# A change to a kernel

A Trainium2 kernel in raw Bass. Each change is traced through the code before it is run; then its result is given, and at the end why.

## The inputs

From the reference program:

~~~python
kernel_name = 'mk_decoder_preln_d1_seqx_r4_e86fe8'
~~~

The reference program's inputs, by name, type and shape:

~~~text
x: float32 [16, 256, 512]
fside_S2_0: float32 [256]
ctx_2048: float32 [16, 256, 512]
L0_attn_w_qkv: float32 [1536, 512]
L0_attn_w_proj: float32 [512, 512]
L0_xattn_k: float32 [32, 512]
L0_ffn_gate_w: float32 [512, 1536]
L0_ffn_up_w: float32 [512, 1536]
L0_ffn_down_w: float32 [1536, 512]
L0_ffn_gate_scale: float32 [1536]
L0_ffn_up_scale: float32 [1536]
L0_ffn_down_scale: float32 [512]
~~~

## The kernel

This version passes the check below. Parts that the changes do not touch are left out, as marked.

~~~python
from contextlib import ExitStack
import concourse.bass as bass
from concourse import mybir
F32 = mybir.dt.float32
F16 = mybir.dt.float16
BF16 = mybir.dt.bfloat16
I16 = mybir.dt.int16
I32 = mybir.dt.int32
ALU = mybir.AluOpType
ACT = mybir.ActivationFunctionType
AXIS = mybir.AxisListType
P = 128
# ... lines 13 to 22 left out
    def wait_ge(self, sem, value):
        if value > self.seen.get(sem, 0):
            self.eng.wait_ge(sem, value)
            self.seen[sem] = value
# ... lines 27 to 34 left out
class Banks:
    def __init__(self, tiles):
        self.tiles, self.n, self.freed, self.of = tiles, 0, [None] * len(tiles), {}
    def take(self, key, waits, released_by):
        i = self.n % len(self.tiles)
        self.n += 1
        if self.freed[i] is not None:
            waits.wait_ge(*self.freed[i])
        self.freed[i] = released_by
        self.of[key] = self.tiles[i]
        return self.tiles[i]
def decoder_kernel(nc, x, skip, ctx_in, w_qkv, w_proj, k_turned, w_gate, w_up, w_down,
                   gate_scale, up_scale, down_scale, x1_dram, wq8_dram, out):
    V, S, G, T, Y = nc.vector, nc.scalar, nc.gpsimd, nc.tensor, nc.sync
    B, N, C = x.shape
    HEADS, D = 16, C // 16
    CB = C // P
    NT = N // P
    M_HEADS, M_POS = k_turned.shape[0], N // k_turned.shape[0]
# ... lines 54 to 66 left out
    NX, NPACK, NP = 8, 3, 3
    HIGH_ON_ACT = (1, 2, 3, 4, 5, 6, 7)
    with ExitStack() as ctx:
# ... lines 70 to 73 left out
        def signal(name):
            return ctx.enter_context(nc.semaphore(name))
# ... lines 76 to 85 left out
        skips = sb(ctx, "skips", [P, M_HEADS, M_POS], F32)
        GROUP = 4
# ... lines 88 to 98 left out
        misc1 = Banks(misc_tiles + [pb(part1, "misc2", [P, 512], F32)])
# ... lines 100 to 137 left out
        GROUPS = M_HEADS // GROUP
        MT = B * M_POS
        L = C
        LB = L // P
# ... lines 142 to 144 left out
        misc2 = Banks(misc_tiles)
# ... lines 146 to 153 left out
        c_sb = q("c_sb", [P, L], F32)
        hankel = q("hankel", [P, L], F32)
        toep = [q(f"toep{i}", [P, L], F32) for i in range(2)]
        cT = [q(f"cT{i}", [P, LB, MT], F32) for i in range(2)]
        x_grp = [q(f"x_grp{i}", [P, GROUP, C], F32) for i in range(3)]
        v_sb = q("v_sb", [P, L], F32)
        planes = q("planes", [P, 2, L], I16)
        vT = q("vT", [P, LB, MT], F32)
# ... lines 162 to 171 left out
        oT = [q(f"oT{i}", [P, LB, MT], F32) for i in range(2)]
# ... lines 173 to 185 left out
        x1_head = x1_dram.rearrange("(b h i) c -> h b i c", h=M_HEADS, i=M_POS)
        out_head = out.rearrange("b (h i) c -> h b i c", h=M_HEADS)
        ctx_head = ctx_in.rearrange("b (h i) c -> h b i c", h=M_HEADS)
# ... lines 189 to 209 left out
        high_act, high_dve, low_done = signal("p_high_act"), signal("p_high_dve"), signal("p_low")
        pv_pe, pv_out = signal("pv_pe"), signal("pv_out")
        o_mult, omax_done, ostep_done, oscale_done = signal("o_mult"), signal("omax"), signal("ostep"), signal("oscale")
        o_sum, o_round, c2_done = signal("o_sum"), signal("o_round"), signal("c2")
        oqT_pe, oqT_done = signal("oqT_pe"), signal("oqT")
        proj_pe, x1_done = signal("proj_pe"), signal("x1")
        fw_in, fw_stored = signals("fw_in", 2), signal("fw_stored")
        fw_mask, fw_pow_done, fw_scaled, fw_added, fw_taken = (signal("fw_mask"), signal("fw_pow"), signal("fw_scaled"),
                                                               signal("fw_added"), signal("fw_taken"))
        m_xin, m_cin, m_tin = signals("m_xin", GROUP), signal("m_cin"), signal("m_tin")
# ... lines 220 to 226 stand in the diff
        m_own, m_sh, m_shc = signal("m_own"), signal("m_sh"), signal("m_shc")
        m_y, m_zm, m_z, m_o, m_x2 = signal("m_y"), signal("m_zm"), signal("m_z"), signal("m_o"), signal("m_x2")
        gate_up_in, down_in = signal("gate_up_in"), signal("down_in")
        d_in = signals("d_in", 2)
        d_pow_done, d_added, d_taken = signal("d_pow"), signal("d_added"), signal("d_taken")
        mx_done, mall_done, bound_done = signal("mx"), signal("mall"), signal("bound")
        f_var, f_rstd, f_shift, f_n, f_nh, f_nl = (signal("f_var"), signal("f_rstd"), signal("f_shift"),
                                                   signal("f_n"), signal("f_nh"), signal("f_nl"))
        f_turned = signal("f_turned")
        f_tr, f_T, f_gu, f_silu, f_fuse = signal("f_tr"), signal("f_T"), signal("f_gu"), signal("f_silu"), signal("f_fuse")
# ... lines 237 to 274 left out
        def high_done(n):
            b, p = divmod(n, PAIRS)
            if p in HIGH_ON_ACT:
                return high_act, b * len(HIGH_ON_ACT) + HIGH_ON_ACT.index(p) + 1
            other = [i for i in range(PAIRS) if i not in HIGH_ON_ACT]
            return high_dve, b * len(other) + other.index(p) + 1
# ... lines 281 to 310 left out
        HEAD_STEPS = 2 * LB
# ... lines 312 to 315 left out
        MIX_STEPS = M_HEADS * HEAD_STEPS
        ALL_STEPS = UNIT_AT + (GROUPS - 1) * GROUP_STEPS + UNIT_STEPS
        DOWN_ORDER = [(t, half) for j in range(0, GROUP, 2) for half in range(2) for t in (j, j + 1)]
        DOWN_END = [2 * IB + DOWN_ORDER.index((t, 1)) for t in range(GROUP)]
# ... lines 320 to 323 left out
                return (y_bank + gu_tiles + [shared_bank])[n % 6]
            return y_bank[n % 2]
        def n_shared(h, s):
            return SHARED_STEPS * (h - SHARED_FROM) + s + 1
        def row_of(h, s):
            return SHARED_ROWS[s // 2]
        SCALE_DOWN_AT = 20
        def groups(g, begin, steps):
            for gi in range(GROUPS):
                k = g - begin - gi * GROUP_STEPS
# ... lines 334 to 342 stand in the diff
            return 4 if h < GROUP else 3
        DOWN_AT, DOWN_PACE = 3, 3
        def turned(n):
            return 16 * 2 * GROUP * n
        def down_block(g, at):
            ib, k = divmod(g - DOWN_AT - at, DOWN_PACE)
            return ib if k == 0 and 0 <= ib < IB else None
        def on_gpsimd(h):
            return 1 <= h < GROUP
        def kv_counts(heads):
            more = sum(2 for h in range(heads) if on_gpsimd(h))
            return 2 * heads - more, 2 * heads + more
# ... lines 355 to 359 left out
        def tensor_program(tensor):
            w = Waits(tensor)
            def turn_weights(i):
                for ob in range(WB):
                    freed = (wT_act, 2 * i + ob // 2 + 1) if ob % 2 == 0 else (wT_dve, 2 * i + ob // 2 + 1)
                    w.wait_ge(const_done, C_BASE)
                    bank = misc1.take(("wT", i, ob), w, freed)[:].bitcast(BF16)
# ... lines 367 to 370 left out
            def weight_total(pieces, use):
                n = len(pieces)
                bank = misc1.take(("wtot", use), w, (wscale_done, use + 1))
# ... lines 374 to 376 left out
            def spread_c(b):
                bank = misc1.take(("cbc", b), w, (cbc_done, b + 1))
# ... lines 379 to 383 left out
            def turn_xq(b, j):
                w.wait_ge(xround_done, NT * (b + 1))
                bank = misc1.take(("xqT", b, j), w, (xqT_done, 2 * b + j + 1))
# ... lines 387 to 391 left out
            def multiply_qk(b, g2):
                qk, g0 = g2 // 2, (g2 % 2) * 2
                bank = misc1.take(("qk", b, g2), w, (qk_scaled, 4 * b + g2 + 1))
# ... lines 395 to 402 left out
            def multiply_v(b, t):
                bank = misc1.take(("v", b, t), w, (v_low, 2 * b + t + 1))
# ... lines 405 to 424 left out
            def turn_max(use):
                bank = misc1.take(("mT", use), w, (mT_low, use + 1))
# ... lines 427 to 468 left out
            def turn_oq(b, t):
                w.wait_ge(o_round, NT * b + t + 1)
                bank = misc1.take(("oqT", b, t), w, (oqT_done, 2 * b + t + 1))
# ... lines 472 to 474 left out
            def project_out(b, t):
                bank = misc1.take(("proj", b, t), w, (x1_done, out_count(b, t)))
# ... lines 477 to 482 left out
            def turn_c(h, banks):
                bank = banks.take(("cT", h), w, (m_cT, h + 1))
                w.wait_ge(m_cin, 16 * (h + 1))
                for lb in range(LB):
                    made = T.transpose(bank[:, lb * P:(lb + 1) * P], c_sb[:, lb * P:(lb + 1) * P], ident[:])
# ... lines 488 to 502 left out
            bank = misc1.take("tab", w, (tab_done, 1))
            w.wait_ge(rows_in, 32)
            T.transpose(bank[:, 0:2 * IB], rows_s[:], ident[0:2 * IB, 0:2 * IB]).then_inc(tab_pe, 1)
            for t in STEPS:
# ... lines 507 to 512 left out
                for b, k in batches(t, FINISH, 14):
                    if b < B - 2:
                        if k in OUT_TURN_AT:
                            turn_oq(b, OUT_TURN_AT.index(k))
                        if k in OUT_AT:
                            project_out(b, OUT_AT.index(k))
                    elif b == B - 2:
                        if k in NEXT_TURN_AT:
                            turn_oq(b, NEXT_TURN_AT.index(k))
# ... lines 522 to 529 left out
                for b, k in project_steps(t):
                    if k < 4:
                        multiply_qk(b, k)
                    elif k in V_AT:
                        multiply_v(b, V_AT.index(k))
# ... lines 535 to 545 left out
            misc2.freed[:] = misc1.freed[:2]
            w.wait_ge(*misc1.freed[2])
            w.wait_ge(max_done, B * PAIRS)
            def turn_v(h):
                bank = misc2.take(("vT", h), w, (m_vT, h + 1))
                w.wait_ge(m_v, h + 1)
                for lb in range(LB):
                    made = T.transpose(bank[:, lb * P:(lb + 1) * P], v_sb[:, lb * P:(lb + 1) * P], ident[:])
                made.then_inc(m_vtr, 1)
            def prepare(h, k):
                if k == 2 and 0 < h < C_TURNED_FROM:
                    turn_c(h, misc2)
                if k == 3 and h < V_TURNED_FROM:
# ... lines 559 to 572 left out
            def mix(h, s):
# ... lines 574 to 583 left out
                elif lb == 0:
                    made = T.matmul(to, tap(h, 0), keys_values(h, 0, half), start=True, stop=True)
                elif lb == 2:
                    w.wait_ge(m_own, 2 * (h - SHARED_FROM) + 1)
                    made = T.matmul(to, toep_own[:, 0, :], keys_values(h, 1, half), start=True, stop=True)
                elif lb == 1:
                    w.wait_ge(m_own, 2 * (h - SHARED_FROM) + 2)
                    made = T.matmul(to, toep_own[:, 2, :], keys_values(h, 2, half), start=True, stop=True)
                else:
                    T.matmul(to, toep_own[:, 1, :], keys_values(h, 0, half), start=True, stop=False)
# ... lines 594 to 600 stand in the diff
                made.then_inc(m_o, 1)
            def turn_fn(gi, cb):
                bank = misc2.take(("fT", gi, cb), w, (f_T, cb + 1))
                bb = bank[:].bitcast(F16).rearrange("p (s n) -> p s n", s=2)
                w.wait_ge(f_nh, GROUP * (gi + 1))
                w.wait_ge(f_nl, GROUP * (gi + 1))
                for part, src in ((0, fnh), (1, fnl)):
                    for t in range(GROUP):
                        made = T.transpose(bb[:, part, t * P:(t + 1) * P], src[:, t, cb * P:(cb + 1) * P], ident_h[:])
                made.then_inc(f_tr, 1)
            def gate_up(gi, ib, which):
# ... lines 612 to 617 left out
                bank = gu.take(("gu", gi, ib, which), w, freed)
# ... lines 619 to 623 left out
            def down(gi, t, second):
                w.wait_ge(d_taken, IB)
                n = IB * (gi + 1) if second else IB * gi + IB // 2 + 1
                if not second:
                    gu.take(("down", gi, t), w, (f_y, GROUP * gi + t + 1))
# ... lines 629 to 631 left out
                for ib in range(IB // 2 + 1, IB) if second else range(IB // 2 + 1):
                    for part, src in ((0, fuH[:, ib, :]), (1, fuL[ib])):
                        made = T.matmul(bank[:], src[:, t * P:(t + 1) * P], wd[:, ib, :],
                                        start=ib == 0 and part == 0, stop=ib == IB - 1 and part == 1)
                if second:
                    made.then_inc(f_down, 1)
            gu.freed[:] = [(m_zm, 2 * LB * GROUP)] * 3
            for k in range(PREPARE_STEPS):
                prepare(0, k)
            part1_done(w)
            for g in range(ALL_STEPS):
                h, s = divmod(g, HEAD_STEPS)
                if g < MIX_STEPS:
# ... lines 645 to 651 stand in the diff
                        turn_fn(gi, 2 * (k - 5))
                        turn_fn(gi, 2 * (k - 5) + 1)
                for gi, u in groups(g, UNIT_AT, UNITS):
                    if u < 2 * IB:
                        gate_up(gi, u // 2, u % 2)
                    else:
                        t, second = DOWN_ORDER[u - 2 * IB]
                        down(gi, t, second == 1)
                if h < M_HEADS - 1:
                    prepare(h + 1, s)
        def vector_program(vector):
            w = Waits(vector)
            chain = Chain(w, vec_step)
            def stats_in(b):
                xs, sm = x_sb[b % NX], small[b % 4]
# ... lines 667 to 670 left out
                for t in range(NT):
                    chain.wait()
                    chain.step(V.bn_stats(stats[:, t, :], xs[:, t, :]))
# ... lines 674 to 687 left out
            def magnitude(i):
                w.wait_ge(wraw_in[i], 16)
                V.tensor_reduce(out=wsums[:, i:i + 1], in_=wraw[i][:], op=ALU.add, axis=AXIS.XY,
                                apply_absolute_value=True).then_inc(wsum_done, 1)
            def weight_scale(n, at, use):
                w.wait_ge(wtot_pe, use + 1)
                bank = misc1.of["wtot", use]
                chain.step(V.tensor_reduce(out=ws[:, at:at + 1], in_=bank[:, 0:n], op=ALU.add, axis=AXIS.X))
# ... lines 696 to 699 left out
            def ternary(i):
# ... lines 701 to 706 left out
                dst, o_first = (wqkvT, i * C) if i < 3 else (wprojT, 0)
                for ob in range(1, WB, 2):
                    w.wait_ge(wtr_pe, WB * i + ob + 1)
                    src = misc1.of["wT", i, ob][:].bitcast(BF16)[:, 0:CB * P].rearrange("p (c o) -> p c o", c=CB)
                    V.tensor_copy(dst[:, :, o_first + ob * P:o_first + (ob + 1) * P], src).then_inc(wT_dve, 1)
# ... lines 712 to 758 left out
            def finish(b, k):
# ... lines 760 to 762 left out
                if k == 0:
# ... lines 764 to 766 left out
                    chain.step(V.tensor_tensor(raw[:, 0, :, 0:D], raw[:, 0, :, 0:D], raw[:, 0, :, VW:VW + D], ALU.add))
# ... lines 768 to 786 left out
            def add_out(b, t):
                xs, c2 = x_sb[b % NX], osmalls[b % 2][:, NT * 3:NT * 4]
                w.wait_ge(proj_pe, out_count(b, t))
                V.scalar_tensor_tensor(out=xs[:, t, :], in0=misc1.of["proj", b, t][:], scalar=c2[:, t:t + 1],
                                       in1=xs[:, t, :], op0=ALU.mult, op1=ALU.add).then_inc(x1_done, 1)
            def finish_last():
# ... lines 793 to 798 left out
                chain.step(V.tensor_tensor(raw[:, 0, :, 0:D], raw[:, 0, :, 0:D], raw[:, 0, :, VW:VW + D], ALU.add))
# ... lines 800 to 867 left out
            for t in STEPS:
# ... lines 869 to 880 left out
                for b, k in project_steps(t):
                    if 1 <= k < 5:
                        scale_qk(b, k - 1)
                    if k in V_SPLIT_AT:
                        split_v(b, V_SPLIT_AT.index(k))
# ... lines 886 to 902 left out
            def prepare(h, k):
                xs, sm = x_grp[h // GROUP % 3][:, h % GROUP, :], mstat[h % 2]
                mean, var, rstd, shift = (sm[:, 6 + j:7 + j] for j in range(4))
                if k == 0:
# ... lines 907 to 911 left out
                    chain.step(V.bn_stats(sm[:, 0:6], xs))
# ... lines 913 to 915 left out
                    V.tensor_scalar(rstd, var, EPS, None, ALU.add).then_inc(m_var, 1)
# ... lines 917 to 920 left out
                if k in (4, 5) and not on_gpsimd(h):
                    lb = k - 4
                    w.wait_ge(m_cT, h + 1)
                    w.wait_ge(m_vT, h + 1)
                    if h >= 2:
                        w.wait_ge(m_y, 2 * LB * (h - 1))
                    V.tensor_tensor(
                        kv[LB * (h % 2) + lb][:],
                        vT[:, lb, :].rearrange("p (b i) -> p b i", b=B).unsqueeze(2).broadcast_to([P, B, M_POS, M_POS]),
                        cT[h % 2][:, lb, :].rearrange("p (b j) -> p b j", b=B).unsqueeze(3).broadcast_to([P, B, M_POS, M_POS]),
                        ALU.mult).then_inc(m_kv, 1)
            def sum_skip(h):
# ... lines 933 to 935 left out
                V.tensor_reduce(out=g_skip[:], in_=kv_skip[:], op=ALU.add, axis=AXIS.X).then_inc(m_g, 1)
            def weigh_sum(n):
# ... lines 938 to 941 left out
                w.wait_ge(m_cT, h + 1)
                bank = row_bank(n)
                y = bank[:].rearrange("p (b j i) -> p b j i", b=HB, i=M_POS)
                weight = cT[h % 2][:, lb, own].rearrange("p (b i) -> p b i", b=HB).unsqueeze(2).broadcast_to([P, HB, M_POS, M_POS])
                if h >= SHARED_FROM and lb > 0:
                    for step, part in enumerate({1: (1, 2), 2: (0, 1), 3: (0, 2)}[lb]):
                        w.wait_ge(m_shc, n_shared(h, 2 * part + half))
                        op = ALU.subtract if lb == 1 and step == 0 else ALU.add
                        chain.step(V.tensor_tensor(bank[:], shared[2 * part + half][:], bank[:], op))
                        chain.wait()
                w.wait_ge(m_z, n)
# ... lines 953 to 964 stand in the diff
                w.wait_ge(f_silu, n + 1)
                w.wait_ge(f_gu, 2 * n + 2)
                w.wait_ge(bound_done, 1)
                if n >= 2:
                    w.wait_ge(f_fl, n - 1)
                V.scalar_tensor_tensor(out=fu[n % 2][:], in0=gu.of["gu", gi, ib, 1][:], scalar=us[:, ib:ib + 1],
                                       in1=sil[n % 2][:], op0=ALU.mult, op1=ALU.mult).then_inc(f_fuse, 1)
            def norm(gi, k):
                xg, sm = x_grp[gi % 3], fstat[gi % 2]
                mv = sm[:, 6:6 + 2 * GROUP]
                rstd, shift = sm[:, 6 + 2 * GROUP:6 + 3 * GROUP], sm[:, 6 + 3 * GROUP:6 + 4 * GROUP]
                if k in (0, 1):
# ... lines 977 to 983 stand in the diff
                        chain.step(V.bn_aggr(mv[:, 2 * t:2 * t + 2], sm[:, 0:6]))
                    if k == 1:
                        chain.wait()
                        V.tensor_scalar(rstd, mv[:, 1::2], EPS, None, ALU.add).then_inc(f_var, 1)
                elif k == 2:
                    w.wait_ge(f_rstd, gi + 1)
                    V.scalar_tensor_tensor(out=shift, in0=mv[:, 0::2], scalar=-1.0, in1=rstd, op0=ALU.mult,
                                           op1=ALU.mult).then_inc(f_shift, 1)
            def unit(gi, u):
                if 2 <= u <= 2 * IB and u % 2 == 0:
                    fuse(gi, u // 2 - 1)
                if u - 1 in DOWN_END:
                    t = DOWN_END.index(u - 1)
# ... lines 997 to 1030 left out
            for k in range(PREPARE_STEPS):
                prepare(0, k)
                if k == 0:
                    w.wait_ge(c2_done, B + 1)
                    add_out(B - 1, 1)
                if k == 1:
                    fuse_bound()
            part1_done(w)
            for g in range(ALL_STEPS):
                h, s = divmod(g, HEAD_STEPS)
                if 0 < g <= MIX_STEPS:
# ... lines 1042 to 1048 stand in the diff
                for gi, k in groups(g, GROUP_NORM_AT, NORM_STEPS):
                    norm(gi, k)
                if h < M_HEADS - 1:
                    prepare(h + 1, s)
                if (ib := down_block(g, 0)) is not None:
                    down_weights(ib)
                if g == SCALE_DOWN_AT:
                    scale_down()
        def scalar_program(scalar):
            w = Waits(scalar)
            def moments(b):
                sm = small[b % 4]
                w.wait_ge(stats_done, b + 1)
                S.activation(sm[:, 4:6], sm[:, 1:2 * NT:2], ACT.Copy, bias=EPS)
                S.activation(sm[:, 14:16], sm[:, 0:2 * NT:2], ACT.Copy, scale=-1.0).then_inc(var_done, 1)
            def step_in(b):
                sm = small[b % 4]
                w.wait_ge(xmax_done, b + 1)
                S.activation(sm[:, 12:14], sm[:, 8:10], ACT.Copy, scale=1.0 / 127.0).then_inc(c_done, 1)
            def normalise(b):
                xs, sm = x_sb[b % NX], small[b % 4]
# ... lines 1070 to 1072 left out
                for t in range(NT):
                    made = S.activation(xn[:, t, 0:C], xs[:, t, :], ACT.Identity, bias=sm[:, 6 + t:7 + t], scale=sm[:, 4 + t:5 + t])
                made.then_inc(xn_done, 1)
            def round_in(b, t):
# ... lines 1077 to 1080 left out
                S.activation(xn[:, t, 0:C], xn[:, t, 0:C], ACT.Copy, bias=ROUND, scale=sm[:, 10 + t:11 + t]).then_inc(xround_done, 1)
            def diagonal(b):
# ... lines 1083 to 1087 left out
                for t in range(NT):
                    made = S.activation(diag[:, t, :], ident[:], ACT.Copy, scale=sm[:, 12 + t:13 + t])
                made.then_inc(diag_done, 1)
            def copy_c(b):
# ... lines 1092 to 1094 left out
                S.activation(cbc[b % 2][:], misc1.of["cbc", b][:, 0:N], ACT.Copy).then_inc(cbc_done, 1)
            def copy_xqT(b, j):
# ... lines 1097 to 1099 left out
                src = misc1.of["xqT", b, j][:].rearrange("p (c n) -> p c n", c=2)
                S.activation(xqT[b % 3][:, 2 * j:2 * j + 2, :], src, ACT.Copy, bias=-ROUND).then_inc(xqT_done, 1)
            def round_weights(i):
# ... lines 1103 to 1105 left out
                S.activation(wraw[i][:], wraw[i][:], ACT.Copy, bias=ROUND, scale=ws[:, 2 * use + 1:2 * use + 2]).then_inc(wround_done, 1)
            def copy_weights(i):
                dst, o_first = (wqkvT, i * C) if i < 3 else (wprojT, 0)
                for ob in range(0, WB, 2):
                    w.wait_ge(wtr_pe, WB * i + ob + 1)
                    src = misc1.of["wT", i, ob][:].bitcast(BF16)[:, 0:CB * P].rearrange("p (c o) -> p c o", c=CB)
                    S.activation(dst[:, :, o_first + ob * P:o_first + (ob + 1) * P], src, ACT.Copy).then_inc(wT_act, 1)
            def high_qk(b, g2):
# ... lines 1114 to 1117 left out
                S.activation(qkhl[b % 2][:, qk, 0, g0:g0 + 2, :], qkt[n % 3][:], ACT.Copy).then_inc(qk_high, 1)
            def high_max(use):
# ... lines 1120 to 1123 left out
                S.activation(nmT[use % 2][0:32, :], misc1.of["mT", use][0:32, 0:N], ACT.Copy).then_inc(mT_high, 1)
# ... lines 1125 to 1130 left out
            def high_part(n):
# ... lines 1132 to 1134 left out
                S.activation(pH[n % NP][:], pT[n % NP][:], ACT.Copy).then_inc(high_act, 1)
            def weighed(n):
# ... lines 1137 to 1141 left out
                S.activation(oraw[b % 2][:, :, 2 * p:2 * p + 2, :], acc, ACT.Copy).then_inc(pv_out, 1)
            def finish(b, k):
                osmall = osmalls[b % 2]
                am, step, inv, c2 = (osmall[:, NT * j:NT * (j + 1)] for j in range(4))
                if k == 3:
# ... lines 1147 to 1149 left out
                    S.activation(step, am, ACT.Copy, scale=1.0 / 127.0).then_inc(ostep_done, 1)
                for t in range(NT):
                    if k == OUT_ROUND_AT[t]:
                        w.wait_ge(oscale_done, b + 1)
                        S.activation(o_sb[:, t, 0:C], o_sb[:, t, 0:C], ACT.Copy, bias=ROUND, scale=inv[:, t:t + 1]).then_inc(o_round, 1)
                if k == OUT_ROUND_AT[1]:
# ... lines 1156 to 1158 left out
                    S.activation(c2, step, ACT.Copy, scale=ws[:, 5:6]).then_inc(c2_done, 1)
                copy_at = NEXT_COPY_AT if b == B - 2 else OUT_COPY_AT
                if k in copy_at:
                    copy_oqT(b, copy_at.index(k))
            def copy_oqT(b, t):
# ... lines 1164 to 1166 left out
                src = misc1.of["oqT", b, t][:].rearrange("p (c n) -> p c n", c=CB)
                S.activation(oqT[:, :, t * P:(t + 1) * P], src, ACT.Copy, bias=-ROUND).then_inc(oqT_done, 1)
            def finish_last():
# ... lines 1170 to 1174 left out
                for t in range(NT):
                    w.wait_ge(omax_done, b + t + 1)
                    S.activation(step[:, t:t + 1], am[:, t:t + 1], ACT.Copy, scale=1.0 / 127.0).then_inc(ostep_done, 1)
                    w.wait_ge(oscale_done, b + t + 1)
                    S.activation(o_sb[:, t, 0:C], o_sb[:, t, 0:C], ACT.Copy, bias=ROUND, scale=inv[:, t:t + 1]).then_inc(o_round, 1)
# ... lines 1180 to 1184 left out
                    S.activation(c2[:, t:t + 1], step[:, t:t + 1], ACT.Copy, scale=ws[:, 5:6]).then_inc(c2_done, 1)
                copy_oqT(b, 1)
            def scale_piece(n):
                w.wait_ge(fw_pow_done, n + 1)
                S.activation(fw_pow[n % 2][:], fw_pow[n % 2][:], ACT.Copy, scale=FP8_STEP).then_inc(fw_scaled, 1)
            def turn_taps(h):
# ... lines 1191 to 1193 left out
                S.activation(toep[h % 2][:], hankel[:, ::-1], ACT.Copy).then_inc(m_toep, 1)
            def copy_cT(h, banks):
# ... lines 1196 to 1199 left out
                S.activation(cT[h % 2][:].rearrange("p a b -> p (a b)"), banks.of["cT", h][:], ACT.Copy).then_inc(m_cT, 1)
# ... lines 1201 to 1270 left out
                    turn_taps(0)
                    copy_cT(0, misc1)
            scored(w)
            def prepare(h, k):
                if k == 0 and h > 0:
                    turn_taps(h)
                if k == (2 if h < V_TURNED_FROM else 1):
                    xs, sm = x_grp[h // GROUP % 3][:, h % GROUP, :], mstat[h % 2]
                    w.wait_ge(m_shift, h + 1)
                    if h < V_TURNED_FROM:
# ... lines 1281 to 1286 stand in the diff
                        split_v(h)
                    if h >= C_TURNED_FROM:
                        join_c(h)
                    elif h > 0:
                        copy_cT(h, misc2)
                if k == 3 and h >= V_TURNED_FROM:
                    join_v(h)
                elif k == 3:
                    w.wait_ge(m_vtr, h + 1)
                    if h > 0:
# ... lines 1297 to 1324 stand in the diff
                    w.wait_ge(m_zm, 2 * LB * (h - 1) + (4 if s // 2 == 1 else 6) + s % 2 + 1)
                S.activation(shared[s][:], shared_bank[:], ACT.Copy).then_inc(m_shc, 1)
            def silu(gi, ib):
                n = IB * gi + ib
                w.wait_ge(f_gu, 2 * n + 1)
                w.wait_ge(tab_done, 1)
                if n >= 2:
                    w.wait_ge(f_fuse, n - 1)
                S.activation(sil[n % 2][:], gu.of["gu", gi, ib, 0][:], ACT.Silu, scale=gs[:, ib:ib + 1]).then_inc(f_silu, 1)
            def high_fu(gi, ib):
# ... lines 1335 to 1338 left out
                S.activation(fuH[:, ib, :], fu[n % 2][:], ACT.Copy).then_inc(f_fh, 1)
            def norm(gi, k):
                sm = fstat[gi % 2]
                rstd, shift = sm[:, 6 + 2 * GROUP:6 + 3 * GROUP], sm[:, 6 + 3 * GROUP:6 + 4 * GROUP]
                if k in (2, 3):
                    for t in (2 * (k - 2), 2 * (k - 2) + 1):
# ... lines 1345 to 1348 left out
                        S.activation(fn[n % 2][:], x_grp[gi % 3][:, t, :], ACT.Identity, bias=shift[:, t:t + 1],
# ... lines 1350 to 1353 left out
                        S.activation(fnh[:, t, :], fn[n % 2][:], ACT.Copy).then_inc(f_nh, 1)
                elif k in (5, 6) and gi == GROUPS - 1:
                    for cb in (2 * (k - 5), 2 * (k - 5) + 1):
# ... lines 1357 to 1359 left out
                        src = misc2.of["fT", gi, cb][:].bitcast(F16).rearrange("p (s n) -> p s n", s=2)
                        S.activation(fT[:, cb, :, :], src, ACT.Copy).then_inc(f_T, 1)
# ... lines 1362 to 1369 left out
            for k in range(PREPARE_STEPS):
                prepare(0, k)
            part1_done(w)
            for g in range(ALL_STEPS):
                h, s = divmod(g, HEAD_STEPS)
                if SHARED_FROM <= h < M_HEADS and s < SHARED_STEPS:
                    copy_shared(h, s)
                for gi, u in groups(g, UNIT_AT, UNITS):
                    unit(gi, u)
                for gi, k in groups(g, GROUP_NORM_AT, NORM_STEPS):
# ... lines 1380 to 1385 stand in the diff
            w = Waits(gpsimd)
            chain = Chain(w, pool_step)
            G.memset(ident[:], 0.0).then_inc(const_done, 1)
            w.wait_ge(const_done, 1)
            G.affine_select(out=ident[:], in_=ident[:], compare_op=ALU.not_equal, fill=1.0, base=0,
                            pattern=[[-1, P]], channel_multiplier=1).then_inc(const_done, 1)
            G.memset(ones[:], 1.0).then_inc(const_done, 1)
            G.memset(minus_half[:], -0.5).then_inc(const_done, 1)
            G.memset(xn[:, :, C], EPS).then_inc(const_done, 1)
            w.wait_ge(const_done, C_IDENT)
# ... lines 1396 to 1432 left out
            def sum_parts(b):
                raw = oraw[b % 2]
                w.wait_ge(pv_out, PAIRS * (b + 1))
                G.tensor_tensor(raw[:, 1, :, 0:D], raw[:, 1, :, 0:D], raw[:, 1, :, VW:VW + D], ALU.add).then_inc(o_sum, 1)
            def add_piece(n):
                w.wait_ge(fw_scaled, n + 1)
                G.tensor_tensor(fw_raw[n % 2][:], fw_raw[n % 2][:], fw_pow[n % 2][:], ALU.add).then_inc(fw_added, 1)
# ... lines 1440 to 1473 left out
            def prepare(h, k):
# ... lines 1475 to 1480 left out
                if k == 6 and h >= SHARED_FROM:
# ... lines 1482 to 1484 left out
                    G.tensor_tensor(kv_sum[:], block(h, 0), block(h, 1), ALU.add).then_inc(m_kvs, 1)
# ... lines 1486 to 1489 left out
            def make_kv(h, lb):
                w.wait_ge(m_cT, h + 1)
                w.wait_ge(m_vT, h + 1)
                if h >= 2:
                    w.wait_ge(m_y, 2 * LB * (h - 1))
                G.tensor_tensor(
                    block(h, lb),
                    vT[:, lb, :].rearrange("p (b i) -> p b i", b=B).unsqueeze(2).broadcast_to([P, B, M_POS, M_POS]),
                    cT[h % 2][:, lb, :].rearrange("p (b j) -> p b j", b=B).unsqueeze(3).broadcast_to([P, B, M_POS, M_POS]),
                    ALU.mult).then_inc(m_kvp, 1)
            def make_own(h):
# ... lines 1501 to 1503 left out
                chain.step(G.tensor_tensor(toep_own[:, 0:2, :], taps[:, 0:2, :], taps[:, 2:3, :].broadcast_to([P, 2, P]), ALU.add))
                chain.wait()
                G.tensor_tensor(toep_own[:, 0:2, :], taps[:, 1::2, :], toep_own[:, 0:2, :], ALU.subtract).then_inc(m_own, 1)
            def within(h, s):
                if s == 0 and h >= SHARED_FROM:
# ... lines 1509 to 1513 left out
                    G.tensor_tensor(kv12[:], block(h, 1), block(h, 2), ALU.add).then_inc(m_kvs, 1)
                if s == 1:
                    make_kv(h, 3)
                if s == 2 and h >= SHARED_FROM:
                    w.wait_ge(m_sh, n_shared(h, 1))
                    G.tensor_tensor(kv_sum[:], block(h, 0), block(h, 2), ALU.add).then_inc(m_kvs, 1)
                if s == 3:
                    if h >= SHARED_FROM:
                        taps = toep[h % 2][:].rearrange("p (d c) -> p d c", d=LB)
                        G.tensor_tensor(toep_own[:, 2, :], taps[:, 0, :], taps[:, 1, :], ALU.add).then_inc(m_own, 1)
# ... lines 1524 to 1527 left out
                    if h > 0:
                        w.wait_ge(m_g, h)
                    G.tensor_tensor(kv_skip[:], diagonal, skips[:, h:h + 1, :].broadcast_to([P, LB * B, M_POS]),
                                    ALU.mult).then_inc(m_kvk, 1)
            def spread_skip(h):
                w.wait_ge(m_g, h + 1)
                if h > 0:
                    w.wait_ge(m_oc, h)
                G.tensor_tensor(c_skip[:].rearrange("p l (b j) -> p (l b) j", b=B), cT[h % 2][:].rearrange("p l (b j) -> p (l b) j", b=B),
                                g_skip[:].unsqueeze(2).broadcast_to([P, LB * B, M_POS]), ALU.mult).then_inc(m_ck, 1)
            def add_skip(h):
# ... lines 1539 to 1544 stand in the diff
                if ib >= IB - 4:
                    w.wait_ge(d_taken, IB)
                G.tensor_tensor(fuL[ib][:], fu[n % 2][:], fuH[:, ib, :], ALU.subtract).then_inc(f_fl, 1)
            def norm(gi, k):
                if k == 1:
                    rstd = fstat[gi % 2][:, 6 + 2 * GROUP:6 + 3 * GROUP]
                    w.wait_ge(f_var, gi + 1)
                    G.tensor_tensor(rstd, rstd, minus_half[:, 0:GROUP], ALU.pow).then_inc(f_rstd, 1)
                elif k in (3, 4):
                    for t in (2 * (k - 3), 2 * (k - 3) + 1):
                        n = GROUP * gi + t
# ... lines 1556 to 1559 left out
            def unit(gi, u):
# ... lines 1561 to 1564 left out
                if u - 2 in DOWN_END:
                    t = DOWN_END.index(u - 2)
                    n = GROUP * gi + t
                    w.wait_ge(f_y, n + 1)
                    G.tensor_tensor(yo[n % 2][:], yo[n % 2][:], x_grp[gi % 3][:, t, :], ALU.add).then_inc(f_out, 1)
            def down_weights(ib):
                raw, pw = d_raw[ib % 2], d_pow[ib % 2]
                w.wait_ge(d_pow_done, ib + 1)
                G.tensor_tensor(raw[:], raw[:], pw[:], ALU.add).then_inc(d_added, 1)
# ... lines 1574 to 1578 left out
            for g in range(ALL_STEPS):
                h, s = divmod(g, HEAD_STEPS)
                if h < M_HEADS:
                    within(h, s)
                if g == MIX_STEPS or (s == 1 and 1 <= h < M_HEADS):
                    add_skip(h - 1)
                if s == 7 and h < M_HEADS:
                    spread_skip(h)
                for gi, u in groups(g, UNIT_AT, UNIT_STEPS):
                    unit(gi, u)
                for gi, k in groups(g, GROUP_NORM_AT, NORM_STEPS):
# ... lines 1590 to 1595 stand in the diff
            w = Waits(sync)
            def load_x(b):
                if b >= NX:
                    w.wait_ge(x1_out[b % NX], 16 * (b // NX))
                Y.dma_start(x_sb[b % NX][:], x[b].rearrange("(t p) c -> p t c", p=P)).then_inc(x_in[b % 4], 16)
            def pack_qk(b):
                pack = packs[b % NPACK]
                hl = qkhl[b % 2][:].rearrange("p q l g n -> p (q l) g n")
                w.wait_ge(qk_high, 4 * (b + 1))
                w.wait_ge(qk_low, 4 * (b + 1))
                if b >= NPACK:
                    w.wait_ge(st_pe, PAIRS * (b - NPACK + 1))
                for r in range(R):
                    for j in range(4):
                        q_part, k_part = j // 2, j % 2
                        Y.dma_start(pack[j * D:(j + 1) * D, :, r, :, :],
                                    hl[r * D:(r + 1) * D, q_part:3 + k_part:2 + k_part - q_part, :, :]).then_inc(packed[b % NPACK], 16)
            def store_half(b, t):
                w.wait_ge(x1_done, out_count(b, t))
                Y.dma_start(x1_dram[b * N + t * P:b * N + (t + 1) * P, :], x_sb[b % NX][:, t, :]).then_inc(x1_last[t], 16)
            def store_x1(b):
                w.wait_ge(x1_done, 2 * (b + 1))
                Y.dma_start(x1_dram[b * N:(b + 1) * N, :].rearrange("(t p) c -> p t c", p=P),
                            x_sb[b % NX][:]).then_inc(x1_out[b % NX], 16)
            def load_piece(n):
# ... lines 1621 to 1627 left out
                Y.dma_start(fw_raw[n % 2][:], (w_gate, w_up)[m][cb * P:(cb + 1) * P, o * PIECE:(o + 1) * PIECE]).then_inc(fw_in[n % 2], 16)
            def store_piece(n):
                m, at = divmod(n, PIECES // 2)
                w.wait_ge(fw_taken, n + 1)
                Y.dma_start(wq8[m, at], fw_out[:]).then_inc(fw_stored, 16)
            def load_ctx(h):
                if h <= C_TURNED_FROM:
                    w.wait_ge(m_ctr, h)
                else:
                    w.wait_ge(m_cT, h)
                Y.dma_start(c_sb[:], ctx_head[h]).then_inc(m_cin, 16)
            def load_taps(h):
                w.wait_ge(m_toep, h)
                turned = bass.AP(tensor=k_turned.tensor, offset=h * k_turned.shape[1], ap=[[1, P], [1, L]])
                Y.dma_start(hankel[:], turned).then_inc(m_tin, 16)
            load_x(0)
            qkv_view = w_qkv.rearrange("(g t p) c -> g p t c", p=P, t=WB)
            for i in range(3):
                Y.dma_start(wraw[i][:], qkv_view[i]).then_inc(wraw_in[i], 16)
            load_x(1)
            Y.dma_start(wraw[3][:], w_proj.rearrange("(g t p) c -> g p t c", p=P, t=WB)[0]).then_inc(wraw_in[3], 16)
# ... lines 1649 to 1673 left out
            def load_first(h):
                x1_stored_but_two(w)
                Y.dma_start(x_grp[0][0:(B - 2) * M_POS, h, :], x1_head[h, 0:B - 2]).then_inc(m_xin[h], 16)
            def load_rows(b, h):
                w.wait_ge(x1_done, out_count(b, 0))
                Y.dma_start(x_grp[0][b * M_POS:(b + 1) * M_POS, h, :],
                            x_sb[b % NX][h * M_POS:(h + 1) * M_POS, 0, :]).then_inc(m_xrows[h], 16)
            def load_x1(h):
# ... lines 1682 to 1685 left out
                Y.dma_start(x_grp[gi % 3][:, h % GROUP, :], x1_head[h]).then_inc(m_xin[h % GROUP], 16)
# ... lines 1687 to 1690 left out
            def gate_up_load(k):
                m, cb = divmod(k, CB)
                n = INNER // PIECE
                Y.dma_start((wg, wu)[m][:, cb, :].rearrange("p (n c) -> p n c", c=PIECE),
                            wq8[m, cb * n:(cb + 1) * n].rearrange("n p c -> p n c")).then_inc(gate_up_in, 16)
            def down_load(ib):
                if ib >= 2:
                    w.wait_ge(d_taken, ib - 1)
                Y.dma_start(d_raw[ib % 2][:], w_down[ib * P:(ib + 1) * P, :]).then_inc(d_in[ib % 2], 16)
            def turn_fn(gi, t):
                w.wait_ge(f_nl, GROUP * gi + t + 1)
                if gi > 0:
                    w.wait_ge(f_gu, 2 * IB * gi)
# ... lines 1704 to 1716 stand in the diff
                Y.dma_start(out_head[n], yo[n % 2][:]).then_inc(f_stored[n % 2], 16)
            for h in range(2):
                load_first(h)
            for b in (B - 2, B - 1):
                for h in range(2):
                    load_rows(b, h)
            for t in range(NT):
                for b in (B - 2, B - 1):
                    store_half(b, t)
            load_taps(1)
            load_ctx(1)
            part1_done(w)
            Y.dma_start(down_bc[:], down_scale.rearrange("(o c) -> o c", o=1).broadcast_to([P, C])).then_inc(down_in, 16)
            for g in range(ALL_STEPS):
                h, s = divmod(g, HEAD_STEPS)
                if s == 4 and h + 2 < M_HEADS:
                    prepare(h + 2)
                if s == 7 and C_TURNED_FROM <= h + 2 < M_HEADS:
# ... lines 1735 to 1740 stand in the diff
                    down_load(0)
                    down_load(1)
                if (ib := down_block(g, 1)) is not None and ib + 2 < IB:
                    down_load(ib + 2)
                for gi, k in groups(g, GROUP_NORM_AT, NORM_STEPS):
                    if k in (3, 4) and gi < GROUPS - 1:
                        turn_fn(gi, 2 * (k - 3))
                        turn_fn(gi, 2 * (k - 3) + 1)
                for gi, u in groups(g, UNIT_AT, UNIT_STEPS):
                    if u - 3 in DOWN_END:
                        store_out(gi, DOWN_END.index(u - 3))
            for i in range(2):
                w.wait_ge(f_stored[i], 16 * (M_HEADS // 2))
# ... lines 1754 to 1781 left out
~~~

## The check

Each version is built for the chip and then run in the instruction-level simulator with its race detector on. The run must end, and the outputs must be finite and agree with the reference within bounds. A version can fail by a data race, a semaphore race, a deadlock, NaN or inf, wrong values, a read of memory that it has not written, or a refusal by the build. The simulator fills memory that was never written with NaN and refuses most reads of bytes that still belong to an earlier tile.

## Change 1, to the kernel above

~~~diff
--- before.py
+++ after.py
@@ -220,7 +220,7 @@
         m_xrows = signals("m_xrows", 2)
         m_toep, m_var, m_rstd, m_shift, m_v = (signal("m_toep"), signal("m_var"), signal("m_rstd"),
                                                signal("m_shift"), signal("m_v"))
-        m_csplit, m_cturned, m_vsplit, m_vturned = signal("m_csplit"), signal("m_cturned"), signal("m_vsplit"), signal("m_vturned")
+        m_split, m_turned, m_ojoin, m_xsum = signal("m_split"), signal("m_turned"), signal("m_ojoin"), signal("m_xsum")
         m_ctr, m_cT, m_vtr, m_vT = signal("m_ctr"), signal("m_cT"), signal("m_vtr"), signal("m_vT")
         m_kvk, m_g, m_ck, m_oc, skips_in = signal("m_kvk"), signal("m_g"), signal("m_ck"), signal("m_oc"), signal("skips_in")
         m_kv, m_kvp, m_kvs = signal("m_kv"), signal("m_kvp"), signal("m_kvs")
@@ -334,9 +334,20 @@
                 if 0 <= k < steps:
                     yield gi, k
         C_TURNED_FROM, V_TURNED_FROM = 2, 5
-        def planes_read(w, heads):
-            if heads > V_TURNED_FROM:
-                w.wait_ge(m_vturned, 16 * (heads - V_TURNED_FROM))
+        O_TURNED_FROM = GROUP
+        def by_transfer(h):
+            return O_TURNED_FROM <= h < M_HEADS and h % GROUP != GROUP - 1
+        def n_transfer(heads):
+            return sum(by_transfer(h) for h in range(heads))
+        def outputs_read(h):
+            return (m_ojoin, n_transfer(h + 1)) if by_transfer(h) else (m_o, h + 1 - n_transfer(h + 1))
+        def outputs_added(h):
+            return (m_xsum, n_transfer(h + 1)) if by_transfer(h) else (m_x2, h + 1 - n_transfer(h + 1))
+        PLANES = [use for h in range(M_HEADS) for use, there in
+                  ((("v", h + 1), V_TURNED_FROM <= h + 1 < M_HEADS), (("o", h - 1), by_transfer(h - 1)),
+                   (("c", h + 2), C_TURNED_FROM <= h + 2 < M_HEADS)) if there]
+        def n_planes(what, h):
+            return PLANES.index((what, h)) + 1
         def words(tile):
             return tile.bitcast(I16).rearrange("p (n s) -> p n s", s=2)
         def back_at(h):
@@ -594,7 +605,7 @@
                     made = T.matmul(to, tap(h, 0), keys_values(h, 3, half), start=False, stop=True)
                 made.then_inc(m_y, 1)
             def turn_back(h):
-                bank = misc2.take(("o", h), w, (m_x2, h + 1))
+                bank = misc2.take(("o", h), w, outputs_added(h))
                 w.wait_ge(m_oc, h + 1)
                 for lb in range(LB):
                     made = T.transpose(bank[:, lb * P:(lb + 1) * P], oT[h % 2][:, lb, :], ident[:])
@@ -645,7 +656,7 @@
                     mix(h, s)
                     if h >= SHARED_FROM and s < SHARED_STEPS:
                         mix_shared(h, s)
-                if g == MIX_STEPS or (1 <= h < M_HEADS and s == back_at(h)):
+                if g == MIX_STEPS or (1 <= h < M_HEADS and s == back_at(h) and not by_transfer(h - 1)):
                     turn_back(h - 1)
                 for gi, k in groups(g, GROUP_NORM_AT, NORM_STEPS):
                     if k in (5, 6) and gi == GROUPS - 1:
@@ -953,12 +964,12 @@
                 V.tensor_tensor(z[:], y, weight, ALU.mult).then_inc(m_zm, 1)
                 w.wait_ge(m_zm, n + 1)
                 if h >= 2:
-                    w.wait_ge(m_o, h - 1)
+                    w.wait_ge(*outputs_read(h - 2))
                 V.tensor_reduce(out=oT[h % 2][:, lb, own].rearrange("p (b j) -> p b j", b=HB),
                                 in_=z[:], op=ALU.add, axis=AXIS.X).then_inc(m_z, 1)
             def add_mixed(h):
                 xs = x_grp[h // GROUP % 3][:, h % GROUP, :]
-                w.wait_ge(m_o, h + 1)
+                w.wait_ge(m_o, h + 1 - n_transfer(h + 1))
                 V.tensor_tensor(xs, misc2.of["o", h][:], xs, ALU.add).then_inc(m_x2, 1)
             def fuse(gi, ib):
                 n = IB * gi + ib
@@ -977,7 +988,7 @@
                     if gi >= 2:
                         w.wait_ge(f_n, GROUP * (gi - 1))
                     for t in (2 * k, 2 * k + 1):
-                        w.wait_ge(m_x2, GROUP * gi + t + 1)
+                        w.wait_ge(*outputs_added(GROUP * gi + t))
                         chain.wait()
                         chain.step(V.bn_stats(sm[:, 0:6], xg[:, t, :]))
                         chain.wait()
@@ -1042,7 +1053,7 @@
                     weigh_sum(g - 1)
                 if s == 6 and h < M_HEADS:
                     sum_skip(h)
-                if g == MIX_STEPS or (1 <= h < M_HEADS and s == back_at(h) + (h % GROUP > 0)):
+                if g == MIX_STEPS or (1 <= h < M_HEADS and s == back_at(h) + (h % GROUP > 0) and not by_transfer(h - 1)):
                     add_mixed(h - 1)
                 for gi, u in groups(g, UNIT_AT, UNIT_STEPS):
                     unit(gi, u)
@@ -1281,6 +1292,8 @@
                         w.wait_ge(m_vtr, h)
                     else:
                         w.wait_ge(m_vT, h)
+                    if n_transfer(h - 2) > 0:
+                        w.wait_ge(m_xsum, n_transfer(h - 2))
                     S.activation(v_sb[:], xs, ACT.Identity, bias=sm[:, 9:10], scale=sm[:, 8:9]).then_inc(m_v, 1)
                 if k == 2:
                     if h >= V_TURNED_FROM:
@@ -1297,28 +1310,34 @@
                         w.wait_ge(m_kv, kv_counts(h)[0])
                         w.wait_ge(m_kvp, kv_counts(h)[1])
                     S.activation(vT[:].rearrange("p a b -> p (a b)"), misc2.of["vT", h][:], ACT.Copy).then_inc(m_vT, 1)
+            def split(what, h, src):
+                w.wait_ge(m_turned, 16 * (n_planes(what, h) - 1))
+                S.activation(planes[:], words(src).rearrange("p n s -> p s n"), ACT.Copy).then_inc(m_split, 1)
+            def join(dst, turned_to):
+                return S.activation(words(dst), turned_to.bitcast(I16).rearrange("p (s n) -> p n s", s=2), ACT.Copy)
             def split_c(h):
                 w.wait_ge(m_cin, 16 * (h + 1))
-                if h > C_TURNED_FROM:
-                    w.wait_ge(m_cturned, 16 * (h - C_TURNED_FROM))
-                planes_read(w, h)
-                S.activation(planes[:], words(c_sb[:]).rearrange("p n s -> p s n"), ACT.Copy).then_inc(m_csplit, 1)
+                split("c", h, c_sb[:])
             def split_v(h):
                 w.wait_ge(m_v, h + 1)
-                w.wait_ge(m_cturned, 16 * (h - C_TURNED_FROM + 1))
-                S.activation(planes[:], words(v_sb[:]).rearrange("p n s -> p s n"), ACT.Copy).then_inc(m_vsplit, 1)
+                split("v", h, v_sb[:])
+            def split_o(h):
+                w.wait_ge(m_oc, h + 1)
+                split("o", h, oT[h % 2][:].rearrange("p a b -> p (a b)"))
             def join_v(h):
-                w.wait_ge(m_vturned, 16 * (h - V_TURNED_FROM + 1))
+                w.wait_ge(m_turned, 16 * n_planes("v", h))
                 w.wait_ge(m_kv, kv_counts(h)[0])
                 w.wait_ge(m_kvp, kv_counts(h)[1])
-                S.activation(words(vT[:].rearrange("p a b -> p (a b)")),
-                             v_sb[:].bitcast(I16).rearrange("p (s n) -> p n s", s=2), ACT.Copy).then_inc(m_vT, 1)
+                join(vT[:].rearrange("p a b -> p (a b)"), v_sb[:]).then_inc(m_vT, 1)
             def join_c(h):
-                w.wait_ge(m_cturned, 16 * (h - C_TURNED_FROM + 1))
+                w.wait_ge(m_turned, 16 * n_planes("c", h))
                 w.wait_ge(m_z, 2 * LB * (h - 1))
                 w.wait_ge(m_ck, h - 1)
-                S.activation(words(cT[h % 2][:].rearrange("p a b -> p (a b)")),
-                             c_sb[:].bitcast(I16).rearrange("p (s n) -> p n s", s=2), ACT.Copy).then_inc(m_cT, 1)
+                join(cT[h % 2][:].rearrange("p a b -> p (a b)"), c_sb[:]).then_inc(m_cT, 1)
+            def join_o(h):
+                w.wait_ge(m_turned, 16 * n_planes("o", h))
+                w.wait_ge(m_vT, min(h + 3, M_HEADS))
+                join(v_sb[:], oT[h % 2][:].rearrange("p a b -> p (a b)")).then_inc(m_ojoin, 1)
             def copy_shared(h, s):
                 w.wait_ge(m_sh, n_shared(h, s))
                 if h > SHARED_FROM:
@@ -1380,6 +1399,10 @@
                     norm(gi, k)
                 if h < M_HEADS - 1:
                     prepare(h + 1, s)
+                if s == 3 and by_transfer(h - 1):
+                    split_o(h - 1)
+                if s == 5 and by_transfer(h - 1):
+                    join_o(h - 1)
                 if s == 6 and C_TURNED_FROM <= h + 2 < M_HEADS:
                     split_c(h + 2)
         def gpsimd_program(gpsimd):
@@ -1539,6 +1562,10 @@
                 w.wait_ge(m_ck, h + 1)
                 w.wait_ge(m_z, 2 * LB * (h + 1))
                 G.tensor_tensor(oT[h % 2][:], oT[h % 2][:], c_skip[:], ALU.add).then_inc(m_oc, 1)
+            def add_turned(h):
+                xs = x_grp[h // GROUP % 3][:, h % GROUP, :]
+                w.wait_ge(m_ojoin, n_transfer(h + 1))
+                G.tensor_tensor(xs, xs, v_sb[:], ALU.add).then_inc(m_xsum, 1)
             def low_fu(gi, ib):
                 n = IB * gi + ib
                 w.wait_ge(f_fh, n + 1)
@@ -1590,6 +1617,8 @@
                     norm(gi, k)
                 if h < M_HEADS - 1:
                     prepare(h + 1, s)
+                if s == 6 and by_transfer(h - 1):
+                    add_turned(h - 1)
                 if (ib := down_block(g, 1)) is not None:
                     down_weights(ib)
         def sync_program(sync):
@@ -1704,13 +1733,17 @@
                 for part, src in ((0, fnh), (1, fnl)):
                     Y.dma_start(fT[:, :, part, t * P:(t + 1) * P], src[:, t, :], transpose=True).then_inc(f_turned, 16)
             def turn_v(h):
-                w.wait_ge(m_vsplit, h - V_TURNED_FROM + 1)
+                w.wait_ge(m_split, n_planes("v", h))
                 Y.dma_start(v_sb[:].bitcast(I16).rearrange("p (g n) -> p g n", n=P),
-                            planes[:].rearrange("p s n -> p (s n)"), transpose=True).then_inc(m_vturned, 16)
+                            planes[:].rearrange("p s n -> p (s n)"), transpose=True).then_inc(m_turned, 16)
             def turn_c(h):
-                w.wait_ge(m_csplit, h - C_TURNED_FROM + 1)
+                w.wait_ge(m_split, n_planes("c", h))
                 Y.dma_start(c_sb[:].bitcast(I16).rearrange("p (g n) -> p g n", n=P),
-                            planes[:].rearrange("p s n -> p (s n)"), transpose=True).then_inc(m_cturned, 16)
+                            planes[:].rearrange("p s n -> p (s n)"), transpose=True).then_inc(m_turned, 16)
+            def turn_o(h):
+                w.wait_ge(m_split, n_planes("o", h))
+                Y.dma_start(oT[h % 2][:].rearrange("p a b -> p (a b)").bitcast(I16).rearrange("p (g n) -> p g n", n=P),
+                            planes[:].rearrange("p s n -> p (s n)"), transpose=True).then_inc(m_turned, 16)
             def store_out(gi, t):
                 n = GROUP * gi + t
                 w.wait_ge(f_out, n + 1)
@@ -1735,6 +1768,8 @@
                     turn_c(h + 2)
                 if s == 2 and V_TURNED_FROM <= h + 1 < M_HEADS:
                     turn_v(h + 1)
+                if s == 3 and by_transfer(h - 1):
+                    turn_o(h - 1)
                 if g < 2 * CB:
                     gate_up_load(g)
                 if g == max(DOWN_AT - 3, 0):
~~~

### Trace

1. The hunks, in order.
- Signals: `m_csplit`, `m_cturned`, `m_vsplit`, `m_vturned` become `m_split`, `m_turned`, `m_ojoin`, `m_xsum`. Four out, four in.
- Helpers: `by_transfer`, `n_transfer`, `outputs_read`, `outputs_added`, `PLANES`, `n_planes`; `planes_read` goes.
- Tensor: `turn_back` frees its bank on `outputs_added(h)` and is skipped for transfer heads.
- Vector: new waits in `weigh_sum`, `add_mixed` and `norm`; `add_mixed` is skipped for transfer heads.
- Scalar: an `m_xsum` wait before the `v_sb` write; `split`/`join` rewritten; `split_o` and `join_o` at s=3 and s=5.
- GpSimd: `add_turned` adds `v_sb` into `x_grp` at s=6.
- Sync: `turn_v` and `turn_c` on the new semaphores; `turn_o` transposes `planes` into `oT` at s=3.

2. Sizes. `bank[...]` as "p (c n)" with c=2 in 512 columns gives N=256, NT=2. `[P, LB, MT]` oT fits 128x128 transposes, so MT = B*M_POS = 128. A bank viewed as (b j i) holds HB*M_POS*M_POS = 512. If HB is B/2, these give M_POS=8, B=16, M_HEADS=32, LB=4, HEAD_STEPS=8. Transfer heads are 4,5,6, 8,9,10, ..., 28,29,30: 21 in all. Heads 0-3 and 7, 11, ..., 31 (11 in all) stay on TensorE.

3. Does `PLANES` match the order in which ScalarE fills `planes`? At head h the list has v(h+1), o(h-1), c(h+2). ScalarE runs `split_v(h+1)` in `prepare(h+1, 2)`, `split_o(h-1)` at s=3 and `split_c(h+2)` at s=6. Sync runs `turn_v` at s=2, `turn_o` at s=3 and `turn_c` under the s=7 condition. First trips: h=0 gives c(2), use 1; h=1 gives c(3), use 2; h=4 gives v(5), c(6); h=5 gives v(6), o(4), c(7). Last: h=31 has only o(30). The orders agree on both queues.

4. Can a `m_turned` wait be met by partial increments of two DMAs? The Trainium skill (DMA page) warns that only a full 16 means all data has landed and that two DMAs in flight on one semaphore can fill a count early. Here `split` waits `16 * (n_planes(what, h) - 1)` before incrementing `m_split`, and the next transpose waits that `m_split`. One transpose is in flight at most. `join_c(h+1)` comes after `split_v(h+1)`, but that split already waited the same or a higher count, so `Waits.seen` drops the second wait. `join_v` at s=3 precedes `split_o`, and `join_o` at s=5 precedes `split_c`. No mixed count arises.

5. Layout of the transferred output. `words(src)` turns `[l, (lb, mt)]` into planes `[l, s, lb*128+mt]`. `turn_o` transposes each 128-column block, giving `[mt, s*512 + lb*128 + l]`. `join` rewrites "p (s n) -> p n s" into `words(v_sb)`, which is fp32 `[mt, c]`. That is what `turn_back` put in its bank, with partition mt matching the x_grp rows (b i). The transpose is 2-byte, into SBUF, from the sync queue, on the same shape as the v and c transposes. The new add has three SBUF operands, legal on GpSimd.

6. Is `oT` overwritten while still needed? `split_o` waits `m_oc >= h+1`, after the last add into it, and `turn_o` waits the `m_split` that follows its read. `join_o` waits the landed DMA. Vector next writes `oT[h % 2]` for head h+2 behind `outputs_read(h)`. Example: head 6 waits `(m_ojoin, 1)` for head 4; head 5 waits `(m_o, 4)` for head 3. Both hold.

7. `v_sb` has three kinds of writer now. At h=5: `join_v(6)` reads it at s=3; `join_o(4)` waits `m_vT >= min(7, 32) = 7`, which is `join_v(6)`, and writes it at s=5; `add_turned(4)` waits `m_ojoin >= 1`. The next v write is `prepare(7, 1)` at h=6, with `n_transfer(5) = 1`, so it waits `m_xsum >= 1`. That covers the read.

8. Is the end covered, where no prepare runs at h=31? `add_turned(29)` reads `v_sb` at h=30, s=6, and `join_o(30)` writes it at h=31, s=5. The last `m_xsum` wait on ScalarE, in `prepare(31, 1)`, is `n_transfer(29)`, which stops at head 28. The suspicion is a write against an unfinished read. However `split_o(30)` waits `m_oc >= 31`, raised by `add_skip(30)` at h=31, s=1, later on GpSimd's queue than `add_turned(29)`. The GpSimd page states that a core starts N+1 only when its share of N is finished and that completion needs all eight cores, so the later completion implies the earlier read is done. `moments` relies on the same kind of cover on ScalarE: only its second activation increments. The edge exists.

9. `x_grp` accesses. `add_turned` follows `m_ojoin`. The bn_stats read of these rows precedes `m_shift`, and the scalar read precedes `m_v`, which `split_v` waited. Vector's `norm` waits `outputs_added`: for head 6, `(m_xsum, 3)`; for head 7, `(m_x2, 8-3=5)`. The later norm stages hang on `f_var`, `f_rstd` and `f_shift`. Lines 1345-1348 and 1682-1685 are left out.

10. Counts on TensorE and Vector. `turn_back` increments `m_o` 11 times; `add_mixed(31)` waits 32-21 = 11. `outputs_added(7)` gives 5, the fifth `add_mixed`. Both skip conditions use the same `by_transfer(h - 1)`, and at g == MIX_STEPS head 31 is on TensorE. Every `misc2.of["o", h]` read has been taken.

11. Deadlock. ScalarE at (h, 3) waits `add_skip(h-1)`, GpSimd s=1, which needs `m_z` 8h from Vector at (h, 0) and `spread_skip` at (h-1, 7). Sync at (h, 3) waits ScalarE (h, 3), whose earlier needs from sync are `turn_v` at s=2 and loads issued at (h-1, 4). ScalarE (h, 5) waits that transpose; GpSimd (h, 6) waits ScalarE (h, 5); ScalarE (h+1, 1) waits GpSimd (h, 6). Vector needs `m_ojoin` only at (h+1, 1). Each new wait points to an earlier step or to an earlier action in the same step, so no cycle appears. Past MIX_STEPS, and for negative heads, `by_transfer` is false, so no stray call occurs.

12. Weighing. The riskiest new access is `join_o(30)` writing `v_sb` against `add_turned(29)`; `w.wait_ge(m_oc, h + 1)` in `split_o` closes it. What remains is an unseen old-count use of `m_o` or `m_x2` in omitted lines. The printed lines show no fault, so the forecast is that it runs to the end with correct values.

Verdict before the run: it passes the check (chance of passing: 86 in 100).

### Result

The version passed the check. It also gave the right result on a Trainium2 chip.

## Why change 1 passed

A near version deadlocked:

~~~text
DeadlockException: Deadlock detected!
simulate(): machine quiescent with 29 timeline(s) still parked — deadlock:
  core 0 I-11845: parked on SemWait { wait: SyncWait { sync_type: semaphore, id: 220, ant_name: Some("m_shc"), wait_mode: sem_ge_imm, wait_value: Some(3), wait_reg: None }, receive_overhead_ns: 7 }
  core 0 I-16634: parked on SemWait { wait: SyncWait { sync_type: semaphore, id: 205, ant_name: Some("m_xsum"), wait_mode: sem_ge_imm, wait_value: Some(1), wait_reg: None }, receive_overhead_ns: 8 }
[cut]
~~~

From that version to this one:

~~~diff
--- before.py
+++ after.py
@@ -1293,6 +1293,6 @@
                     else:
                         w.wait_ge(m_vT, h)
-                    if n_transfer(h - 1) > 0:
-                        w.wait_ge(m_xsum, n_transfer(h - 1))
+                    if n_transfer(h - 2) > 0:
+                        w.wait_ge(m_xsum, n_transfer(h - 2))
                     S.activation(v_sb[:], xs, ACT.Identity, bias=sm[:, 9:10], scale=sm[:, 8:9]).then_inc(m_v, 1)
                 if k == 2:
~~~

The place most easily broken is the reuse of `v_sb`, which now carries a head's values and, between them, an earlier head's turned output. ScalarE's new wait is meant to cover the last GpSimd read, and must not ask for a read that hangs on ScalarE's own later work.

`w.wait_ge(m_xsum, n_transfer(h - 2))` does both. `prepare(h, 1)` runs in loop head h-1 at s=1. Where head h-3 is a transfer head, the last `join_o` queued before it is `join_o(h-3)`, at loop head h-2, s=5; `add_turned(h-3)` reads its result at s=6. `n_transfer(h - 2)` counts exactly the transfer heads up to h-3. `prepare(6, 1)` therefore waits for nothing, and `prepare(7, 1)` waits for 1.

The near version used `n_transfer(h - 1)`. There `prepare(6, 1)`, in loop head 5 at s=1, waits for `m_xsum` to reach 1. That increment is `add_turned(4)`, which waits `m_ojoin` from `join_o(4)`, queued behind the parked wait on the same ScalarE queue at s=5. The message's I-16634, parked on `m_xsum` value 1, is likely this wait. I-11845, on `m_shc` value 3, is likely its consequence: `copy_shared` is on the blocked queue.

The deciding rule is that a wait blocks everything ScalarE issues after it; the Trainium skill (PSUM page) calls the ScalarE queue strict FIFO.

The trace in hindsight. The forecast was right. Step 7 decided it, with `n_transfer(5) = 1` at `prepare(7, 1)`, and step 11 placed ScalarE (h+1, 1) after GpSimd (h, 6).

Step 4 is false as worded: "One transpose is in flight at most". That limit holds for the transposes counted on `m_turned`; the sync queue's `turn_fn` issues others on `f_turned`.

Step 2 rests on the guess "If HB is B/2"; the line for `HB` is left out. Step 11's "Each new wait points to an earlier step" was not traced for the new waits inside `norm`, whose start `GROUP_NORM_AT` is left out. The passes show that no deadlock arose there. Step 11's list of what ScalarE at (h, 3) needs from sync is also incomplete: `join_c(h+1)` at (h, 2) waits for `turn_c(h+1)`, which sync issues at (h-1, 7). That too is an earlier step, so the conclusion stands. The simulator's race detector also accepted `join_o(30)` after `add_turned(29)`, the doubt of step 8.

To carry over. When a staging buffer gains a second use whose release comes back from another engine, check that the wait before its refill counts no release that hangs on the waiting engine's own later work, and still counts the last read before the refill.
